# A change to a kernel

A Trainium2 kernel in raw Bass. Each change is traced through the code before it is run; then its result is given, and at the end why.

## The inputs

From the reference program:

~~~python
kernel_name = 'mk_audio_tower_d1_tok_audfeat1024_r4_b59509'
~~~

The reference program's inputs, by name, type and shape:

~~~text
x: float32 [64, 1, 750]
L0_tok_w1: float32 [32, 1, 15]
L0_tok_b1: float32 [32]
L0_tok_w2: float32 [64, 32, 7]
L0_tok_b2: float32 [64]
L0_tok_w3: float32 [256, 64, 9]
L0_tok_b3: float32 [256]
L0_tok_w4: float32 [256, 8, 3]
L0_tok_b4: float32 [256]
L0_tok_w5: float32 [256, 256, 1]
L0_tok_b5: float32 [256]
L0_tok_rope_freqs: float32 [8]
L0_tok_norm_w: float32 [256]
L0_attn_w_qkv: float32 [256, 3072]
L0_attn_w_out: float32 [1024, 256]
L0_attn_b_out: float32 [256]
L0_attn_ln_gamma: float32 [256]
L0_attn_ln_beta: float32 [256]
L0_ffn_Wg: float32 [256, 8]
L0_ffn_W1: float32 [8, 256, 512]
L0_ffn_W2: float32 [8, 512, 256]
~~~

## The kernel

This version passes the check below. Parts that the changes do not touch are left out, as marked.

~~~python
from contextlib import ExitStack
import concourse.bass as bass
from concourse import mybir
F32 = mybir.dt.float32
F32R = mybir.dt.float32r
BF16 = mybir.dt.bfloat16
ALU = mybir.AluOpType
ACT = mybir.ActivationFunctionType
AX = mybir.AxisListType
P = 128
CLIPS = 64
FRAMES = 5
DIM = 256
KC = DIM // P
# ... lines 15 to 17 left out
EXPERTS, HIDDEN = 8, 512
HK = HIDDEN // P
# ... lines 20 to 23 left out
STACKS = -(-GROUPS // Q4)
SLOTS = STACKS * P
# ... lines 26 to 42 left out
BANK = 512
# ... lines 44 to 46 left out
PAIR_COUNT = HC // 2
UNITS = STACKS * PAIR_COUNT
# ... lines 49 to 56 left out
TURN_BANK = (0, 0, 5)
ORDER = ((0, 0), (0, 1), (0, 2), (1, 0), (1, 1), (1, 2), (2, 0), (2, 1), (3, 0), (3, 1), (2, 2), (3, 2))
UP_BANK = (1, 2, 3, 0)
ACC_BANK = (4, 6)
SHARE_BANK = (7, 5)
FINAL_BANK = (1, 2, 3)
REAL = CLIPS * FRAMES
# ... lines 64 to 70 stand in the diff
PIECE = ECOLS // PIECES
SCALE = float(HEAD_DIM) ** -0.5
PI = 3.14159265358979
TWO_PI_HI, TWO_PI_MID, TWO_PI_LO = 6.28125, 1.9353071693331003e-03, 1.025271e-11
ROUNDER = 12582912.0
LN_EPS, RMS_EPS, ATT_EPS, TOP_EPS = 1e-5, 1e-8, 1e-6, 1e-8
COL_B1, COL_B2, COL_B3, COL_B4, COL_FRAME, COL_FREQ, COL_PHASE, COL_SIGN, SMALL = 0, 1, 2, 4, 6, 7, 39, 71, 103
# ... lines 78 to 81 left out
def build(nc, xw, small, w2, w3, w45, rows, consts, w_qkv, w_out, W1, W2, out):
    with ExitStack() as ctx:
        def sb(name, shape, dt=F32, life=ctx):
            return life.enter_context(nc.sbuf_tensor(name, shape, dt))
        def sem(name):
            return ctx.enter_context(nc.semaphore(name))
# ... lines 88 to 136 left out
        table = sb("table", [P, 32])
        x5 = sb("x5", [P, STACKS, DIM])
        ropa = sb("ropa", [P, STACKS, DIM])
        ropb = sb("ropb", [P, STACKS, DIM])
        h = sb("h", [P, STACKS, DIM])
        xn = sb("xn", [P, STACKS, DIM])
        power = sb("power", [P, STACKS])
# ... lines 144 to 149 stand in the diff
        xT_lo = sb("xT_lo", [P, KC, SLOTS], F32R)
        hb = sb("hb", [P, STACKS, DIM])
        cos_n, sin_n = hb[:, 0, :], hb[:, 1, :]
        bout_hi = hb[:, 2, :].bitcast(F32R)
        prob = sb("prob", [P, DEPTH, Q4 * 2, 32])
        probT = sb("probT", [P, DEPTH, Q4 * 2, 32])
        smax = sb("smax", [P, DEPTH, Q4 * 2])
        ssum = sb("ssum", [P, DEPTH, Q4 * 2])
        gate_hi = sb("gate_hi", [P, KC, EXPERTS], F32R)
        gate_lo = sb("gate_lo", [P, KC, EXPERTS], F32R)
# ... lines 160 to 173 left out
        ps = ctx.enter_context(nc.psum_tensor("ps", [P, 8, BANK], F32))
# ... lines 175 to 180 left out
        pad_zero, edge_zero = sem("pad_zero"), sem("edge_zero")
        table_n, eps_ready = sem("table_n"), sem("eps_ready")
        const_ready, prob_zero = sem("const_ready"), sem("prob_zero")
        conv1_mm, conv1_act = sem("conv1_mm"), sem("conv1_act")
        conv2_mm, conv2_act = sem("conv2_mm"), sem("conv2_act")
        conv3_mm, conv3_act = sem("conv3_mm"), sem("conv3_act")
        conv4_mm, conv4_act = sem("conv4_mm"), sem("conv4_act")
# ... lines 188 to 193 stand in the diff
        stat_ready = [None] + [sem(f"stat_ready{i}") for i in range(1, 4)]
        mv_ready = [None] + [sem(f"mv_ready{i}") for i in range(1, 4)]
        h_ready = sem("h_ready")
        xn_ready, xT_mm, xT_high, xT_low = sem("xn_ready"), sem("xT_mm"), sem("xT_high"), sem("xT_low")
        raw_low_pool = sem("raw_low_pool")
        qkv_high, qkv_low, qkv_low_pool = sem("qkv_high"), sem("qkv_low"), sem("qkv_low_pool")
        proj_mm, proj_out = sem("proj_mm"), sem("proj_out")
# ... lines 201 to 207 left out
        gate_mm, g_step, g_exp, den_ready = sem("gate_mm"), sem("g_step"), sem("g_exp"), sem("den_ready")
# ... lines 209 to 213 left out
        spread_mm, share_out = sem("spread_mm"), sem("share_out")
        acc_out, final_mm, final_dve, final_act = sem("acc_out"), sem("final_mm"), sem("final_dve"), sem("final_act")
        stored, stored_act = sem("stored"), sem("stored_act")
        def v(s, *halves):
            return ("project", [("v", s, half) for half in halves])
        def qk(p, first=0, end=4):
            return ("project", [(kind, hc) for hc in (2 * p, 2 * p + 1) for kind in "qk"][first:end])
# ... lines 221 to 227 stand in the diff
        first_unit = [ORDER.index((0, s)) for s in range(STACKS)]
        last_unit = [ORDER.index((PAIR_COUNT - 1, s)) for s in range(STACKS)]
        items = [it for what, some in plan if what == "project" for it in some]
        item_at = {it: i for i, it in enumerate(items)}
        def proj_bank(i):
            last = i - (len(items) - len(LAST_PROJ_BANK))
            return LAST_PROJ_BANK[last] if last >= 0 else PROJ_BANK + i % PROJ_BANKS
# ... lines 235 to 238 left out
        def slot_free(engine, it):
            p = it[1] // 2
            if p >= 2:
                engine.wait_ge(score_mm, max(u for u in range(UNITS) if ORDER[u][0] == p - 2) + 1)
        piece_order = [4, 5, 0, 2, 1, 3]
        def piece_of(it):
            if it[0] == "v":
# ... lines 246 to 255 stand in the diff
                late_after[e] += [(e + 2, 2), (e + 2, 3)]
            if e >= 2 and e + 3 < EXPERTS:
                late_after[e] += [(e + 4, 0), (e + 4, 1)]
        def late_with(n):
            some, m = late_after[n // HK], n % HK + len(late_after[n // HK]) - HK
            return some[m:m + 1] if m >= 0 else []
        split_order = [it for some in (*split_after.values(), *late_first.values(), *late_after.values()) for it in some]
        def for_pool(j, piece):
            return (j, piece) not in by_dve
        high_at = {it: i + 1 for i, it in enumerate(split_order)}
        low_at = {it: sum(for_pool(*o) == for_pool(*it) for o in split_order[:i + 1])
# ... lines 267 to 281 left out
        def up_at(n):
            return ps[:, UP_BANK[n % HK], 0:REAL]
        def share_ps(e):
            return ps[:, SHARE_BANK[e % 2], 0:REAL]
        def square_at(n):
            return up_at(n) if n >= AHEAD * HK else relu[:, n, :]
        def parts_ready(pe, e, part):
            for piece in (2 * part, 2 * part + 1):
                pe.wait_ge(raw_high, high_at[e + 1, piece])
                pe.wait_ge(raw_low_pool if for_pool(e + 1, piece) else raw_low, low_at[e + 1, piece])
# ... lines 292 to 294 left out
        def product(pe, dst, pairs, start=True, stop=True):
            for i, ((w_hi, w_lo), (x_hi, x_lo)) in enumerate(pairs):
                pe.matmul(dst, w_hi, x_hi, start=(start and i == 0), stop=False)
                pe.matmul(dst, w_hi, x_lo, start=False, stop=False)
                last = pe.matmul(dst, w_lo, x_hi, start=False, stop=(stop and i == len(pairs) - 1))
            return last
        def product_high(pe, dst, pairs):
            for i, ((w_hi, w_lo), (x_hi, x_lo)) in enumerate(pairs):
                pe.matmul(dst, w_hi, x_hi, start=(i == 0), stop=False)
                pe.matmul(dst, w_hi, x_lo, start=False, stop=False)
        def product_rest(pe, dst, pairs):
            for i, ((w_hi, w_lo), (x_hi, x_lo)) in enumerate(pairs):
                last = pe.matmul(dst, w_lo, x_hi, start=False, stop=(i == len(pairs) - 1))
            return last
# ... lines 309 to 316 left out
        def _(sp):
# ... lines 318 to 324 left out
            def load_qkv(some):
                for i in some:
# ... lines 327 to 337 left out
            for j in range(EXPERTS + 1):
# ... lines 339 to 341 left out
                elif j > RAW_SLOTS:
                    if j == RAW_SLOTS + 1:
                        sp.wait_ge(s_turn, UNITS)
                    for piece in range(PIECES):
                        it = (j - RAW_SLOTS, piece)
                        sp.wait_ge(raw_high, high_at[it])
                        sp.wait_ge(raw_low_pool if for_pool(*it) else raw_low, low_at[it])
# ... lines 349 to 364 left out
        def _(pe):
            def keep_warm(n, bank, columns=BANK):
                for _ in range(n):
                    pe.matmul(ps[:, bank, 0:columns], zeros[:, 0:P], zeros[:, 0:columns], start=True, stop=True)
            pe.wait_ge(zeros_ready, 1)
            keep_warm(WARM[0], 7)
# ... lines 371 to 380 left out
            def bias(s):
                pe.matmul(ps[:, CONV5_BANK[s], 0:DIM], ones_s[:], b5_s[:], start=True, stop=False)
            keep_warm(WARM[1], 6)
# ... lines 384 to 397 left out
            bias(2)
# ... lines 399 to 419 left out
            for s in (0, 1):
                bias(s)
            pe.wait_ge(conv4_act, KC)
            for s in range(STACKS):
                for k in range(KC):
                    mm = pe.matmul(ps[:, CONV5_BANK[s], 0:DIM], h4[:, k, P * s:P * (s + 1)], w5_s[:, k, :],
                                   start=False, stop=(k == KC - 1))
                mm.then_inc(conv5_mm, 1)
            def turn(n, s, bank):
                pe.wait_ge(xn_ready, STACKS * n + s + 1)
                for k in range(KC):
                    mm = pe.transpose(ps[:, bank, P * k:P * (k + 1)], xn[:, s, P * k:P * (k + 1)], ident_s)
                mm.then_inc(xT_mm, 1)
            def split_ready(n):
                pe.wait_ge(xT_high, n)
                pe.wait_ge(xT_low, n)
            def copied(i):
                pe.wait_ge(proj_out, i + 1)
                if items[i][0] == "k":
                    pe.wait_ge(k_rest, k_count(i))
            def project(some):
                for it in some:
                    i = item_at[it]
                    piece = piece_order.index(piece_of(it)) + 1
                    pe.wait_ge(qkv_high, piece)
                    pe.wait_ge(qkv_low, piece)
# ... lines 446 to 449 left out
                    if it[0] == "v":
                        _, s, half = it
                        at = 2 * INNER + half * BANK
                        pairs = [((xT_hi[:, k, P * s:P * (s + 1)], xT_lo[:, k, P * s:P * (s + 1)]),
                                  (qkv_hi[:, k, at:at + BANK], qkv_lo[:, k, at:at + BANK])) for k in range(KC)]
                        pe.wait_ge(xT_high, s + 1)
                        product_high(pe, ps[:, bank, :], pairs)
                        pe.wait_ge(xT_low, s + 1)
                        mm = product_rest(pe, ps[:, bank, :], pairs)
                    else:
                        at = (0 if it[0] == "q" else INNER) + it[1] * P
                        mm = product(pe, ps[:, bank, 0:TOK],
                                     [((qkv_hi[:, k, at:at + P], qkv_lo[:, k, at:at + P]),
                                       (moving(xT_hi, k), moving(xT_lo, k))) for k in range(KC)])
# ... lines 464 to 500 left out
            def out_project(u):
                s, p, quads = unit_of(u)
                dst = ps[:, OUT_BANK[s], 0:DIM]
                if u == first_unit[s]:
                    if s == 0:
                        pe.wait_ge(wout_ready, PIECES)
                        pe.wait_ge(bout_ready, 4)
                    copied(max(i for i in range(len(items)) if proj_bank(i) == OUT_BANK[s]))
                    pe.matmul(dst, ones_rl[:], bout_rl[:], start=True, stop=False)
                pe.wait_ge(att_high, u + 1)
                pe.wait_ge(att_low, u + 1)
                a = slice(P * s, P * (s + 1))
                mm = product(pe, dst, [((att_hi[:, hc, a], att_lo[:, hc, a]), (wout_hi[:, hc, :], wout_lo[:, hc, :]))
                                       for hc in (2 * p, 2 * p + 1)], start=False, stop=(u == last_unit[s]))
                if u == last_unit[s]:
                    mm.then_inc(out_mm, 1)
            pe.wait_ge(ld_consts, 16)
            keep_warm(WARM[2], 6)
            turn(0, 0, 0)
            keep_warm(WARM[3], 6)
            def fill(steps):
                for what, arg in steps:
                    if what == "turn 1":
                        turn(0, arg, arg)
                    elif what == "out":
                        out_project(arg)
                    else:
                        if arg[0][0] != "v":
                            split_ready(STACKS)
                        project(arg)
            fill(before_units)
            for u in range(UNITS):
                scores(u)
                fill(fill_a[u])
# ... lines 535 to 541 stand in the diff
                    pe.wait_ge(out_read, 1)
                at, real = TILE * s, min(TILE, REAL - TILE * s)
                whole, rest = divmod(real, GT)
                for m in range(KC):
                    dst, src = ps[:, ACC_BANK[m], :], h[:, s, P * m:P * (m + 1)]
                    if s == 0:
                        pe.matmul(dst[:, 0:REAL], zeros[:, 0:P], zeros[:, 0:REAL], start=True, stop=False)
                    pe.matmul(dst[:, at:at + GT * whole], src, ident_s.rearrange("p (g t) -> p g t", t=32)[:, 0:whole, 0:GT],
                              start=False, stop=False, skip_group_check=True)
# ... lines 551 to 565 stand in the diff
                for m in some:
                    n = HK * e + m
                    if HK <= n <= AHEAD * HK + HK - 1:
                        pe.wait_ge(relu_out, n - HK + 1)
                    elif n >= HK:
                        pe.wait_ge(hid_low, n - HK + 1)
                    pairs = []
                    for k in range(KC):
                        at = k * HIDDEN + P * m
                        pairs.append(((exp_hi[:, slot, at:at + P], exp_lo[:, slot, at:at + P]),
                                      (xT_hi[:, k, first:end], xT_lo[:, k, first:end])))
# ... lines 577 to 587 stand in the diff
                    mm = pe.transpose(ps[0:2 * EXPERTS, SHARE_BANK[1], TILE * s:TILE * (s + 1)],
                                      croot_rl[0:TILE, s, :].bitcast(F32), ident_s[0:TILE, 0:TILE])
                mm.then_inc(root_turned, 1)
            def spread(e):
                pe.wait_ge(spread_ready, 1)
                if e == 0:
                    pe.wait_ge(sel_ready, 1)
# ... lines 595 to 599 left out
            def down(e, m, some=range(HK)):
# ... lines 601 to 603 left out
                for k in some:
# ... lines 605 to 610 left out
                    dst = ps[:, ACC_BANK[m], 0:REAL]
# ... lines 612 to 615 left out
                    if k == HK - 1:
                        mm.then_inc(down_mm, 1)
            def turn_out(m):
                pe.wait_ge(acc_out, m + 1)
                for i in range(STACKS):
                    n = min(P, REAL - P * i)
                    mm = pe.transpose(ps[0:n, FINAL_BANK[i], P * m:P * (m + 1)], acc_s[:, m, P * i:P * i + n], ident_s)
# ... lines 623 to 640 stand in the diff
            turn_roots()
            up(1, range(2, HK))
            spread(0)
            spread(1)
            up(2)
            down(0, 0)
            down(0, 1)
            spread(2)
            for e in range(1, EXPERTS - 1):
                down(e, 0)
                down(e, 1)
                if e + 2 < EXPERTS:
                    spread(e + 2)
                    up(e + 2)
# ... lines 655 to 660 left out
        def _(act):
# ... lines 662 to 667 left out
            for r in range(SETS):
# ... lines 669 to 675 left out
                if edge:
                    rows_, e = edge
                    act.activation(h1[rows_, at + e:at + e + CLIPS], ps[rows_, r, e:e + CLIPS], ACT.Gelu, bias=b1[rows_, :])
                act.activation(h1[:, at + lo:at + hi], ps[:, r, lo:hi], ACT.Gelu, bias=b1).then_inc(conv1_act, 1)
            act.wait_ge(pad_zero, 1)
            for c, (q0, q1) in enumerate(C2_PAIRS):
                act.wait_ge(conv2_mm, c + 1)
                at = PAD3 // 2 + q0
                act.activation(h2[:, at:at + q1 - q0, :].rearrange("p a b -> p (a b)"), ps[:, CONV2_BANK[c], 0:CLIPS * (q1 - q0)],
                               ACT.Gelu, bias=small_s[:, COL_B2:COL_B2 + 1]).then_inc(conv2_act, 1)
            act.wait_ge(angle, 8)
            act.activation(table[:], ang[:, 5, :], ACT.Sin).then_inc(sines, 1)
            for m in range(KC):
                act.wait_ge(conv3_mm, m + 1)
                act.activation(h3[:, m, 1:1 + FRAMES, :].rearrange("p a b -> p (a b)"), ps[:, 2 + m, 0:FRAMES * CLIPS],
                               ACT.Gelu, bias=small_s[:, COL_B3 + m:COL_B3 + m + 1]).then_inc(conv3_act, 1)
            act.wait_ge(pad_zero, 3)
            for m in range(KC):
                act.wait_ge(conv4_mm, m + 1)
                bias = small_s[:, COL_B4 + m:COL_B4 + m + 1]
# ... lines 696 to 698 left out
                act.activation(dst[:, 0:FULL_GROUPS, 0:GT].rearrange("p g (b t) -> p g b t", t=FRAMES),
                               src[:, 0:full, :].rearrange("p (g b) t -> p g b t", b=GROUP_CLIPS), ACT.Gelu, bias=bias)
                act.activation(dst[:, FULL_GROUPS, 0:REST_CLIPS * FRAMES].rearrange("p (b t) -> p b t", t=FRAMES),
                               src[:, full:CLIPS, :], ACT.Gelu, bias=bias).then_inc(conv4_act, 1)
# ... lines 703 to 708 left out
            def scaled(s):
                act.wait_ge(root[0], s + 1)
                act.wait_ge(rope_y, s + 1)
                act.activation(h[:, s, :], ropa[:, s, :], ACT.Copy, scale=rstd[:, 0, s:s + 1]).then_inc(h_ready, 1)
            def turned(n, s, bank):
                act.wait_ge(xT_mm, STACKS * n + s + 1)
                act.activation(turned_to(xT_hi, n, s), turned_ps(n, s, bank), ACT.Copy).then_inc(xT_high, 1)
            def copy_out(some):
                for it in some:
# ... lines 718 to 735 left out
            def exponentials(u):
                act.wait_ge(s_shift, u + 1)
                e = prob[:, u % DEPTH, :, 0:GT]
                act.activation(e, e, ACT.Exp, scale=SCALE).then_inc(s_exp, 1)
            def attended(u):
                act.wait_ge(pv_mm, u + 1)
                if u == 0:
                    act.wait_ge(att_zero, 1)
                dst, src = att_copy(att_hi, u)
                act.activation(dst, src, ACT.Copy).then_inc(att_high, 1)
            def split(j, piece):
                act.wait_ge(ld_raw[j % RAW_SLOTS], 32 * (j // RAW_SLOTS + 1))
                if j <= SPLIT_SLOTS:
                    act.wait_ge(proj_mm, len(items))
                elif piece < PIECES // 2:
                    act.wait_ge(up_mm, HK * (j - SPLIT_SLOTS))
                else:
                    act.wait_ge(down_mm, down_done(j - SPLIT_SLOTS - 1))
                a = slice(PIECE * piece, PIECE * (piece + 1))
                dst = exp_hi[:, (j - 1) % SPLIT_SLOTS, :]
                act.activation(dst[:, a], raw[:, j % RAW_SLOTS, a], ACT.Copy).then_inc(raw_high, 1)
            def follow(steps):
                for what, arg in steps:
                    if what == "project":
                        copy_out(arg)
                    elif what == "turn 1":
                        turned(0, arg, arg)
            turned(0, 0, 0)
            follow(before_units)
            for s in range(STACKS):
                scaled(s)
            for u in range(UNITS):
                exponentials(u)
                follow(fill_a[u])
# ... lines 770 to 779 stand in the diff
            act.activation(ghalf[0:TILE], logit[0:TILE], ACT.Exp, scale=0.5).then_inc(g_exp, 1)
            for n in range(AHEAD * HK):
                act.wait_ge(up_mm, n + 1)
                act.activation(relu[:, n, :], up_at(n), ACT.Relu).then_inc(relu_out, 1)
                for it in late_first.get(n, []):
                    split(*it)
            for e in range(EXPERTS):
                for m in range(HK):
# ... lines 788 to 793 left out
                    for it in late_with(n):
                        split(*it)
            for m in range(KC):
                act.wait_ge(down_mm, down_done(EXPERTS - 1) - KC + m + 1)
                act.activation(acc_s[:, m, :], ps[:, ACC_BANK[m], 0:REAL], ACT.Copy).then_inc(acc_out, 1)
# ... lines 799 to 803 left out
        def _(pool):
# ... lines 805 to 817 left out
            def inverse_root(kind, s, src, scale, eps):
                pool.tensor_scalar(var[:, kind, s:s + 1], src, scale, eps, ALU.mult, ALU.add).then_inc(rstd_var, 1)
                n_root[0] += 1
                pool.wait_ge(rstd_var, n_root[0])
                pool.tensor_tensor(rstd[:, kind, s:s + 1], var[:, kind, s:s + 1], power[:, 0:1], ALU.pow)\
                    .then_inc(root[kind], 1)
            def rms_root(s):
                inverse_root(0, s, ssq[:, s:s + 1], 1.0 / DIM, RMS_EPS)
            def joint_root(s):
                pool.wait_ge(squares, s + 1)
                pool.tensor_scalar(ssq[:, STACKS + s:STACKS + s + 1], ssq[:, s:s + 1], LN_EPS / DIM, LN_EPS * RMS_EPS,
                                   ALU.mult, ALU.add).then_inc(eps_ready, 1)
                pool.wait_ge(mv_ready[1], s + 1)
                pool.wait_ge(eps_ready, s + 1)
                pool.tensor_tensor(var[:, 1, s:s + 1], mv[:, 0, s, 1:2], ssq[:, STACKS + s:STACKS + s + 1], ALU.add)\
# ... lines 833 to 835 left out
                pool.tensor_tensor(rstd[:, 1, s:s + 1], var[:, 1, s:s + 1], power[:, 0:1], ALU.pow).then_inc(root[1], 1)
            def ln_root(kind, s):
                pool.wait_ge(mv_ready[kind], s + 1)
                inverse_root(kind, s, mv[:, kind - 1, s, 1:2], 1.0, ATT_EPS if kind == 2 else LN_EPS)
# ... lines 840 to 865 left out
            for s in range(STACKS):
                pool.tensor_tensor(hb[:, s, :], h[:, s, :], rows_s[:, ROW_BETA, :], ALU.add).then_inc(hb_ready, 1)
            def normed(u):
                pool.wait_ge(s_inv, u + 1)
                e = prob[:, u % DEPTH, :, 0:GT]
                pool.tensor_tensor(e, e, ssum[:, u % DEPTH, :, None].broadcast_to([P, Q4 * 2, GT]), ALU.mult)\
                    .then_inc(s_norm, 1)
            def split(j, piece):
                a = slice(PIECE * piece, PIECE * (piece + 1))
                slot = (j - 1) % SPLIT_SLOTS
                pool.wait_ge(raw_high, high_at[j, piece])
                pool.tensor_tensor(exp_lo[:, slot, a], raw[:, j % RAW_SLOTS, a], exp_hi[:, slot, a].bitcast(F32),
                                   ALU.subtract).then_inc(raw_low_pool, 1)
            def split_out(piece):
                a = slice(PIECE * piece, PIECE * (piece + 1))
# ... lines 881 to 883 left out
                pool.wait_ge(wout_high, piece + 1)
                pool.tensor_tensor(lo[:, a], raw[:, 0, a], hi[:, a].bitcast(F32), ALU.subtract).then_inc(wout_ready, 1)
            for u in range(UNITS):
                normed(u)
                if u < PIECES:
                    split_out(u)
# ... lines 890 to 906 stand in the diff
                for j, piece in late_after[e]:
                    split(j, piece)
        @block.vector
        def _(dve):
            dve.memset(zeros[:], 0.0).then_inc(zeros_ready, 1)
            edge = CLIPS * (BLOCKS - 1)
# ... lines 913 to 923 left out
            angle_step(dve.tensor_scalar(ang[:, 0, :], small_s[:, COL_FREQ:COL_FREQ + 32],
                                         small_s[:, COL_FRAME:COL_FRAME + 1], None, ALU.mult))
            angle_step(dve.tensor_tensor(ang[:, 1, :], ang[:, 0, :], phase, ALU.add))
            angle_step(dve.tensor_scalar(ang[:, 2, :], ang[:, 1, :], 1.0 / (2 * PI), ROUNDER, ALU.mult, ALU.add))
            angle_step(dve.tensor_scalar(ang[:, 2, :], ang[:, 2, :], ROUNDER, None, ALU.subtract))
            angle_step(dve.scalar_tensor_tensor(out=ang[:, 3, :], in0=ang[:, 2, :], scalar=-TWO_PI_HI, in1=ang[:, 0, :],
                                                op0=ALU.mult, op1=ALU.add))
            angle_step(dve.scalar_tensor_tensor(out=ang[:, 4, :], in0=ang[:, 2, :], scalar=-TWO_PI_MID, in1=ang[:, 3, :],
                                                op0=ALU.mult, op1=ALU.add))
            angle_step(dve.tensor_tensor(ang[:, 3, :], ang[:, 4, :], phase, ALU.add))
# ... lines 934 to 948 left out
            dve.tensor_tensor(table[:], table[:], small_s[:, COL_SIGN:COL_SIGN + 32], ALU.mult).then_inc(table_ready, 1)
            dve.wait_ge(table_ready, 1)
            dve.wait_ge(ld_norm, 16)
            for part, at in ((cos_n, 0), (sin_n, 16)):
                dve.tensor_tensor(part.rearrange("p (h d) -> p h d", d=16), table[:, None, at:at + 16].broadcast_to([P, 16, 16]),
                                  rows_s[:, ROW_NORM, :].rearrange("p (h d) -> p h d", d=16), ALU.mult).then_inc(table_n, 1)
# ... lines 955 to 958 left out
            def rope_products(s):
# ... lines 960 to 962 left out
                dve.tensor_tensor(ropa[:, s, :], x5[:, s, :], cos_n, ALU.mult).then_inc(rope_part, 1)
                x, b, sn = (v[:].rearrange("p (h d) -> p h d", d=16) for v in (x5[:, s, :], ropb[:, s, :], sin_n))
                for i in range(2):
                    dve.tensor_tensor(b[:, :, i::2], x[:, :, 1 - i::2], sn[:, :, i::2], ALU.mult).then_inc(rope_part, 1)
            def rope_sum(s):
                dve.wait_ge(rope_part, 3 * (s + 1))
                dve.tensor_tensor(ropa[:, s, :], ropa[:, s, :], ropb[:, s, :], ALU.add).then_inc(rope_y, 1)
            def moments(kind, s, src, ready, count):
# ... lines 971 to 973 left out
                dve.bn_aggr(mv[:, kind - 1, s, :], stats[:, s, :]).then_inc(mv_ready[kind], 1)
            def normalize(kind, s):
                src = ropa if kind == 1 else h
                dve.wait_ge(root[kind], s + 1)
                dve.wait_ge(mv_ready[kind], s + 1)
                dve.tensor_scalar(xn[:, s, :], src[:, s, :], mv[:, kind - 1, s, 0:1], rstd[:, kind, s:s + 1],
                                  ALU.subtract, ALU.mult).then_inc(xn_ready, 1)
            def turned(n, s, bank):
                dve.wait_ge(xT_high, STACKS * n + s + 1)
                dve.tensor_tensor(turned_to(xT_lo, n, s), turned_ps(n, s, bank), turned_to(xT_hi, n, s).bitcast(F32),
                                  ALU.subtract).then_inc(xT_low, 1)
# ... lines 985 to 988 left out
            normalize(1, 0)
            rope_sum(1)
            moments(1, 1, ropa, rope_y, 2)
            turned(0, 0, 0)
            rope_products(2)
            normalize(1, 1)
            rope_sum(2)
            moments(1, 2, ropa, rope_y, 3)
            turned(0, 1, 1)
            normalize(1, 2)
            turned(0, 2, 2)
# ... lines 1000 to 1002 left out
            def k_copy(steps):
                for it in (it for what, some in steps if what == "project" for it in some if it[0] == "k"):
# ... lines 1005 to 1016 left out
            dve.tensor_copy(gate_hi[:], gate_s).then_inc(gate_split, 1)
            dve.wait_ge(gate_split, 1)
            dve.tensor_tensor(gate_lo[:], gate_s, gate_hi[:].bitcast(F32), ALU.subtract).then_inc(gate_split, 1)
# ... lines 1020 to 1032 left out
            def sums(u):
                dve.wait_ge(s_exp, u + 1)
                dve.tensor_reduce(ssum[:, u % DEPTH], prob[:, u % DEPTH, :, 0:GT], AX.X, ALU.add).then_inc(s_sum, 1)
# ... lines 1036 to 1044 left out
            def attended(u):
                dve.wait_ge(att_high, u + 1)
                (dst, src), (hi, _) = att_copy(att_lo, u), att_copy(att_hi, u)
                dve.tensor_tensor(dst, src, hi.bitcast(F32), ALU.subtract).then_inc(att_low, 1)
            def split(j, piece):
                dve.wait_ge(raw_high, high_at[j, piece])
                a = slice(PIECE * piece, PIECE * (piece + 1))
                dst, hi = exp_lo[:, (j - 1) % SPLIT_SLOTS, :], exp_hi[:, (j - 1) % SPLIT_SLOTS, :]
                dve.tensor_tensor(dst[:, a], raw[:, j % RAW_SLOTS, a], hi[:, a].bitcast(F32), ALU.subtract)\
                   .then_inc(raw_low, 1)
            def out_stats(s):
                if s == 0:
                    dve.wait_ge(ld_rows, 16)
                dve.wait_ge(out_mm, s + 1)
                dve.bn_stats(stats[:, s, :], ps[:, OUT_BANK[s], 0:DIM]).then_inc(stat_ready[2], 1)
            def out_mean(s):
                dve.wait_ge(stat_ready[2], s + 1)
                dve.bn_aggr(mv[:, 1, s, :], stats[:, s, :]).then_inc(mv_ready[2], 1)
            def centred(s):
                dve.wait_ge(mv_ready[2], s + 1)
                dve.scalar_tensor_tensor(out=ropa[:, s, :], in0=ps[:, OUT_BANK[s], 0:DIM], scalar=mv[:, 1, s, 0:1],
                                         in1=rows_s[:, ROW_GAMMA, :], op0=ALU.subtract, op1=ALU.mult).then_inc(out_read, 1)
            def residual(s):
                dve.wait_ge(out_read, s + 1)
                dve.wait_ge(root[2], s + 1)
                dve.wait_ge(hb_ready, s + 1)
                dve.scalar_tensor_tensor(out=h[:, s, :], in0=ropa[:, s, :], scalar=rstd[:, 2, s:s + 1],
                                         in1=hb[:, s, :], op0=ALU.mult, op1=ALU.add).then_inc(h_ready, 1)
# ... lines 1073 to 1112 stand in the diff
            def gate():
                n_gate = [0]
                def step(ins):
                    n_gate[0] += 1
                    ins.then_inc(g_step, 1)
                    dve.wait_ge(g_step, n_gate[0])
                def wide(x):
                    return x[0:TILE, :, None].broadcast_to([TILE, STACKS, EXPERTS])
                logits = ps[0:TILE, SHARE_BANK[0], 0:STACKS * EXPERTS].rearrange("p (s e) -> p s e", s=STACKS)
                exps = gprob[0:TILE, :, 0:EXPERTS]
                dve.wait_ge(gate_mm, STACKS)
                step(dve.tensor_reduce(gmax[0:TILE], logits, AX.X, ALU.max))
                step(dve.tensor_tensor(logit[0:TILE], logits, wide(gmax), ALU.subtract))
                dve.wait_ge(g_exp, 1)
                for s in range(STACKS):
                    dve.max(gtop[0:TILE, s, :], gprob[0:TILE, s, 0:EXPERTS])
                step(dve.tensor_reduce(gsum[0:TILE], exps, AX.X, ALU.add))
                step(dve.scalar_tensor_tensor(out=gden[0:TILE, 1, :], in0=gsum[0:TILE], scalar=TOP_EPS,
                                              in1=gtop[0:TILE, :, 0], op0=ALU.mult, op1=ALU.add))
                dve.tensor_tensor(gden[0:TILE, 0, :], gden[0:TILE, 1, :], gtop[0:TILE, :, 1], ALU.add).then_inc(den_ready, 1)
                step(dve.tensor_copy(gfind[0:TILE, :, 0:2], gtop[0:TILE, :, 0:2]))
                for s in range(STACKS - 1):
                    dve.match_replace(gleft[0:TILE, s, :], gfind[0:TILE, s, :], gprob[0:TILE, s, :], -2.0)
                step(dve.match_replace(gleft[0:TILE, STACKS - 1, :], gfind[0:TILE, STACKS - 1, :],
                                       gprob[0:TILE, STACKS - 1, :], -2.0))
                dve.wait_ge(g_exp, 2)
                step(dve.scalar_tensor_tensor(out=ghalf[0:TILE], in0=gleft[0:TILE, :, 0:EXPERTS], scalar=-1.5,
                                              in1=ghalf[0:TILE], op0=ALU.is_lt, op1=ALU.mult))
                dve.wait_ge(root_ready, 1)
                step(dve.tensor_tensor(croot[0:TILE], ghalf[0:TILE],
                                       gden[0:TILE, 1, :, None].broadcast_to([TILE, STACKS, EXPERTS]), ALU.mult))
            def rise(n):
                if n < AHEAD * HK:
                    dve.wait_ge(relu_out, n + 1)
                    dve.wait_ge(spread_mm, n // HK + 1)
                    dve.tensor_tensor(relu[:, n, :], share_ps(n // HK), relu[:, n, :], ALU.mult).then_inc(relu_done, 1)
# ... lines 1149 to 1158 left out
                dve.scalar_tensor_tensor(out=relu[:, n % (2 * HK), :], in0=up_at(n), scalar=0.0, in1=share[:, e % 2, :],
                                         op0=ALU.max, op1=ALU.mult).then_inc(relu_done, 1)
            def low_part(n):
                dve.wait_ge(sq_done, n + 1)
                dve.wait_ge(hid_high, n + 1)
                if n >= 2 * HK:
                    dve.wait_ge(down_mm, down_done(n // HK - 2))
                dve.tensor_tensor(hid_lo[:, n % (2 * HK), :], square_at(n), hid_hi[:, n % (2 * HK), :].bitcast(F32),
                                  ALU.subtract).then_inc(hid_low, 1)
            gate()
            dve.tensor_copy(croot_rl[0:TILE, :, 0:EXPERTS], croot[0:TILE]).then_inc(root_split, 1)
# ... lines 1170 to 1183 stand in the diff
                low_part(n)
                rise(n + 2)
                low_part(n + 1)
                rise(n + 3)
                low_part(n + 2)
                low_part(n + 3)
            for i in (0, 2):
# ... lines 1191 to 1194 left out
def kernel(**inputs):
# ... lines 1196 to 1203 left out
    before = S1 * (PER - 1) + PAD1
# ... lines 1205 to 1245 left out
    gate = a["L0_ffn_Wg"].reshape(KC, P, EXPERTS).transpose(1, 0, 2).reshape(P, -1)
    pick = np.zeros((P, EXPERTS), f)
    pick[:2 * EXPERTS] = np.tile(np.eye(EXPERTS, dtype=f), (2, 1))
    arrays["consts"] = np.concatenate([np.eye(P, dtype=f), mask_q, mask_k, gate, pick], 1)
# ... lines 1250 to 1261 left out
~~~

## The check

Each version is built for the chip and then run in the instruction-level simulator with its race detector on. The run must end, and the outputs must be finite and agree with the reference within bounds. A version can fail by a data race, a semaphore race, a deadlock, NaN or inf, wrong values, a read of memory that it has not written, or a refusal by the build. The simulator fills memory that was never written with NaN and refuses most reads of bytes that still belong to an earlier tile.

## Change 1, to the kernel above

~~~diff
--- before.py
+++ after.py
@@ -64,7 +64,7 @@
 TILE = GT * Q4
 AHEAD = 2
 WARM = (6, 5, 9, 2)
-TAIL_WARM = (2, 4, 2, 2)
+TAIL_WARM = (3, 2, 1)
 RAW_SLOTS, SPLIT_SLOTS = 4, 3
 ECOLS = KC * HIDDEN + HK * DIM
 PIECES = 4
@@ -144,6 +144,7 @@
         ssq = sb("ssq", [P, 2 * STACKS])
         var = sb("var", [P, 4, STACKS])
         rstd = sb("rstd", [P, 4, STACKS])
+        shifted = sb("shifted", [P, STACKS])
         stats = sb("stats", [P, STACKS, 6])
         mv = sb("mv", [P, 3, STACKS, 2])
         xT_hi = sb("xT_hi", [P, KC, SLOTS], F32R)
@@ -188,6 +189,7 @@
         conv5_mm, conv5_act = sem("conv5_mm"), sem("conv5_act")
         angle, sines, table_ready = sem("angle"), sem("sines"), sem("table_ready")
         gate_split, zeros_ready = sem("gate_split"), sem("zeros_ready")
+        mean_turned, shift_ready = sem("mean_turned"), sem("shift_ready")
         rope_part, rope_y = sem("rope_part"), sem("rope_y")
         squares, rstd_var = sem("squares"), sem("rstd_var")
         root = [sem(f"root{i}") for i in range(4)]
@@ -221,7 +223,7 @@
         before_units = [v(0, 0), ("turn 1", 1), v(0, 1), v(1, 0), ("turn 1", 2), v(1, 1), qk(0), v(2, 0)]
         fill_a = {0: [qk(1, 0, 1)], 1: [qk(1, 1, 3)], 2: [qk(1, 3, 4), v(2, 1)], 3: [qk(2, 0, 2)], 4: [qk(2, 2, 4)],
                   5: [qk(3, 0, 1), ("out", 0)], 6: [qk(3, 1, 3)], 7: [qk(3, 3, 4), ("out", 3)], 8: [("out", 1), ("out", 4)],
-                  9: [("out", 2), ("out", 6)], 10: [("out", 5), ("out", 7)], 11: [("out", 8)]}
+                  9: [("out", 2), ("out", 6)], 10: [("out", 5), ("out", 8)], 11: [("out", 7)]}
         fill_b = {u: [] for u in range(UNITS)}
         fill_b[UNITS - 1] = [("out", 9)]
         plan = before_units + [it for u in range(UNITS) for it in (*fill_a[u], *fill_b[u])]
@@ -246,10 +248,10 @@
                 return 4 + it[2]
             return (0 if it[0] == "q" else 2) + it[1] // 4
         split_after = {u: [] for u in range(UNITS)}
-        split_after[7], split_after[8], split_after[9] = [(1, 0), (1, 1)], [(2, 0), (2, 1), (3, 0)], [(1, 2), (1, 3), (3, 1)]
-        split_after[10], split_after[11] = [(2, 2), (2, 3)], [(3, 2), (3, 3)]
+        split_after[7], split_after[8], split_after[9] = [(1, 0), (1, 1)], [(2, 0), (2, 1)], [(3, 0), (1, 2)]
+        split_after[10], split_after[11] = [(3, 1), (2, 2)], [(1, 3), (2, 3), (3, 2), (3, 3)]
         late_first = {4: [(4, 0)], 5: [(4, 1)], 7: [(5, 0), (5, 1)]}
-        by_dve = [(1, 0), (2, 0), (3, 1), (2, 2), (2, 3), (5, 0)]
+        by_dve = [(3, 1), (2, 2), (2, 3), (5, 0)]
         late_after = {e: [] for e in range(EXPERTS)}
         for e in range(1, EXPERTS - 1):
             if e + 1 >= SPLIT_SLOTS:
@@ -535,7 +537,6 @@
                 if u >= 1:
                     pv(u - 1)
                 fill(fill_b[u])
-            keep_warm(TAIL_WARM[0], ACC_BANK[0])
             def add_residual(s):
                 pe.wait_ge(h_ready, STACKS + s + 1)
                 if s == 0:
@@ -551,15 +552,15 @@
                     if rest:
                         pe.matmul(dst[:, at + GT * whole:at + real], src, ident_s[:, 32 * whole:32 * whole + rest],
                                   start=False, stop=False, skip_group_check=True)
+            out_project(UNITS - 2)
             pv(UNITS - 1)
-            out_project(UNITS - 2)
+            keep_warm(TAIL_WARM[0], ACC_BANK[0])
+            out_project(UNITS - 1)
             add_residual(0)
-            out_project(UNITS - 1)
             add_residual(1)
             turn(1, 0, TURN_BANK[0])
             pe.wait_ge(out_read, 2)
             keep_warm(TAIL_WARM[1], SHARE_BANK[0])
-            split_ready(STACKS + 1)
             def up(e, some=range(HK), first=0, end=REAL):
                 parts_ready(pe, e, 0)
                 slot = e % SPLIT_SLOTS
@@ -577,11 +578,16 @@
                     mm = product(pe, ps[:, UP_BANK[m], first:end], pairs)
                     if end == REAL:
                         mm.then_inc(up_mm, 1)
-            def gate(s):
+            def gate_pairs(s):
                 a = slice(TILE * s, TILE * (s + 1))
-                product(pe, ps[0:TILE, SHARE_BANK[0], EXPERTS * s:EXPERTS * (s + 1)],
-                        [((xT_hi[:, k, a], xT_lo[:, k, a]), (gate_hi[:, k, :], gate_lo[:, k, :]))
-                         for k in range(KC)]).then_inc(gate_mm, 1)
+                return (ps[0:TILE, SHARE_BANK[0], EXPERTS * s:EXPERTS * (s + 1)],
+                        [((xT_hi[:, k, a], xT_lo[:, k, a]), (gate_hi[:, k, :], gate_lo[:, k, :])) for k in range(KC)])
+            def gate_high(s):
+                pe.wait_ge(xT_high, STACKS + s + 1)
+                product_high(pe, *gate_pairs(s))
+            def gate_rest(s):
+                pe.wait_ge(xT_low, STACKS + s + 1)
+                product_rest(pe, *gate_pairs(s)).then_inc(gate_mm, 1)
             def turn_roots():
                 pe.wait_ge(root_split, 2)
                 for s in range(STACKS):
@@ -623,18 +629,18 @@
                     if m == KC - 1:
                         mm.then_inc(final_mm, 1)
             pe.wait_ge(gate_split, 2)
-            gate(0)
-            up(0, range(0, 1), 0, TILE)
+            gate_high(0)
+            add_residual(2)
+            gate_rest(0)
+            turn(1, 1, TURN_BANK[1])
             keep_warm(TAIL_WARM[2], UP_BANK[2])
-            turn(1, 1, TURN_BANK[1])
-            add_residual(2)
-            keep_warm(TAIL_WARM[3], UP_BANK[2])
             pe.wait_ge(out_read, STACKS)
             turn(1, 2, TURN_BANK[2])
-            split_ready(STACKS + 2)
-            gate(1)
-            split_ready(STACKS + 3)
-            gate(2)
+            gate_high(1)
+            up(0, range(0, 1), 0, TILE)
+            gate_rest(1)
+            gate_high(2)
+            gate_rest(2)
             up(0, range(0, 1), TILE, REAL)
             up(0, range(1, HK))
             up(1, range(0, 2))
@@ -770,10 +776,17 @@
                 if u >= 1:
                     attended(u - 1)
                 follow(fill_b[u])
+                if u == UNITS - 1:
+                    attended(u)
                 for j, piece in split_after[u]:
                     split(j, piece)
-            attended(UNITS - 1)
+            def normalized(s):
+                act.wait_ge(shift_ready, s + 1)
+                act.activation(xn[:, s, :], h[:, s, :], ACT.Identity, bias=shifted[:, s:s + 1], scale=rstd[:, 3, s:s + 1])\
+                   .then_inc(xn_ready, 1)
             for s in range(STACKS):
+                if s < STACKS - 1:
+                    normalized(s)
                 turned(1, s, TURN_BANK[s])
             act.wait_ge(g_step, 2)
             act.activation(gprob[0:TILE, :, 0:EXPERTS], logit[0:TILE], ACT.Exp).then_inc(g_exp, 1)
@@ -890,17 +903,24 @@
                 for j, piece in split_after[u - 1] if 8 <= u <= 10 else []:
                     if for_pool(j, piece):
                         split(j, piece)
+            def shift_by_mean(s):
+                pool.wait_ge(mv_ready[3], s + 1)
+                pool.tensor_scalar(var[:, 0, s:s + 1], mv[:, 2, s, 0:1], -1.0, 0.0, ALU.mult, ALU.add).then_inc(mean_turned, 1)
+                ln_root(3, s)
+                pool.wait_ge(mean_turned, s + 1)
+                pool.wait_ge(root[3], s + 1)
+                pool.tensor_tensor(shifted[:, s:s + 1], var[:, 0, s:s + 1], rstd[:, 3, s:s + 1], ALU.mult).then_inc(shift_ready, 1)
             ln_root(2, 0)
             ln_root(2, 1)
-            ln_root(3, 0)
-            ln_root(3, 1)
+            shift_by_mean(0)
             ln_root(2, 2)
+            shift_by_mean(1)
             ln_root(3, 2)
             pool.wait_ge(den_ready, 1)
             pool.tensor_tensor(gden[0:TILE, 1, :], gden[0:TILE, 0, :], power[0:TILE, 0:1].broadcast_to([TILE, STACKS]), ALU.pow)\
                 .then_inc(root_ready, 1)
             pool.wait_ge(root_split, 2)
-            for j, piece in (it for some in (split_after[11], *late_first.values()) for it in some):
+            for j, piece in (it for some in (*(split_after[u] for u in (10, 11)), *late_first.values()) for it in some):
                 if for_pool(j, piece):
                     split(j, piece)
             for e in range(EXPERTS):
@@ -1073,40 +1093,37 @@
             def residual_moments(s):
                 moments(3, s, h, h_ready, STACKS + s + 1)
             for u in range(UNITS):
+                if u >= 9:
+                    attended(u - 2)
                 top(u)
                 shift(u)
                 if u >= 1:
                     turn_probs(u - 1)
-                if u >= 2:
+                if 2 <= u < 9:
                     attended(u - 2)
-                if u == UNITS - 1:
-                    out_stats(0)
                 sums(u)
                 inverse(u)
                 k_copy(fill_a[u])
-                for j, piece in split_after[u - 1] if 8 <= u <= 10 else []:
-                    if not for_pool(j, piece):
-                        split(j, piece)
-            out_mean(0)
+                if u == UNITS - 2:
+                    out_stats(0)
+                    out_mean(0)
             centred(0)
+            attended(UNITS - 2)
             turn_probs(UNITS - 1)
-            attended(UNITS - 2)
             out_stats(1)
             out_mean(1)
+            centred(1)
             residual(0)
+            attended(UNITS - 1)
             residual_moments(0)
-            centred(1)
-            attended(UNITS - 1)
             residual(1)
-            residual_moments(1)
-            normalize(3, 0)
             out_stats(2)
             out_mean(2)
             centred(2)
-            turned(1, 0, TURN_BANK[0])
+            residual_moments(1)
             residual(2)
             residual_moments(2)
-            normalize(3, 1)
+            turned(1, 0, TURN_BANK[0])
             normalize(3, 2)
             turned(1, 1, TURN_BANK[1])
             turned(1, 2, TURN_BANK[2])
@@ -1170,14 +1187,13 @@
             dve.wait_ge(root_split, 1)
             dve.tensor_tensor(croot_rl[0:TILE, :, EXPERTS:], croot[0:TILE],
                               croot_rl[0:TILE, :, 0:EXPERTS].bitcast(F32), ALU.subtract).then_inc(root_split, 1)
-            for j, piece in split_after[10]:
-                split(j, piece)
+            for j, piece in (*split_after[10], *split_after[11]):
+                if (j, piece) in by_dve[:2]:
+                    split(j, piece)
             dve.wait_ge(root_turned, 1)
             dve.tensor_copy(spread_in[0:2 * EXPERTS, 0:REAL], ps[0:2 * EXPERTS, SHARE_BANK[1], 0:REAL]).then_inc(spread_ready, 1)
-            for some in late_first.values():
-                for j, piece in some:
-                    if not for_pool(j, piece):
-                        split(j, piece)
+            for j, piece in by_dve[2:]:
+                split(j, piece)
             for n in range(0, HK * EXPERTS, HK):
                 rise(n)
                 rise(n + 1)
~~~

### Trace

1. The hunks in order:
 - `TAIL_WARM` shrinks to three entries.
 - A new buffer `shifted` [128,3] and new semaphores `mean_turned`, `shift_ready` are added.
 - `fill_a` swaps `out 7` and `out 8`; `split_after` and `by_dve` are re-dealt.
 - The PE tail is reordered: `out_project(10)`, `pv(11)`, warm matmuls in bank 4, `out_project(11)`, residuals.
 - `gate` is split into `gate_high` and `gate_rest` (bank 7), and the turns and `up(0)` around it move.
 - ACT takes `attended(11)` earlier and gains `normalized(s)` for s = 0, 1, which writes `xn` and increments `xn_ready`.
 - Pool gains `shift_by_mean`, and its late split list widens to units 10 and 11.
 - The DVE unit loop and tail are reordered; `normalize(3, 0)` and `normalize(3, 1)` go, `normalize(3, 2)` stays. Its late splits are regrouped.

2. Split bookkeeping. Does each consumer order match `high_at` and `low_at`? ACT runs `split_after[u]` by rising u, then `late_first`, which is the order of `split_order`. The DVE pieces in that order are (3,1), (2,2), (2,3), (5,0). The loop over units 10 and 11 filtered by `by_dve[:2]` issues (3,1), (2,2), and `by_dve[2:]` issues (2,3), (5,0). Pool takes units 7 to 9 inside its loop, then 10 and 11, where (1,3), (3,2), (3,3) are its own, then the first late pieces. The counts agree. `up(1, range(0, 2))` needs (2,0), (2,1), which Pool makes in its u=9 trip. `up(2)` needs (3,1), which DVE makes before `spread_ready`, and `up(2)` follows `spread(1)`. These close.

3. Output projection. `ORDER` gives unit 8 = (3,0), 9 = (3,1), 10 = (2,2), 11 = (3,2). New PE order: out 5, out 8 at u=10; out 7, then `pv(10)`, out 9 at u=11; then out 10, `pv(11)`, out 11. `last_unit` is 8, 9, 11, so `out_mm` rises for s = 0, 1, 2 in order. Out 7 precedes out 9 in stack 1, as it must.

4. Can DVE and PE block each other here? At u=10 PE waits `att_low` 9 for out 8. DVE begins u=10 with `attended(8)`, fed by `pv(8)` in PE's u=9 trip and by ACT's `attended(8)` after `exponentials(9)`. DVE then reaches `out_stats(0)` at the end of u=10, needing of PE's output projections only out 8. At u=11 DVE begins with `attended(9)`, fed by `pv(9)`, which PE issues after out 8. Out 10 needs `attended(10)`, placed after `centred(0)`. Out 11 needs `attended(11)`, after `residual(0)`, whose `root[2]` comes from Pool's `ln_root(2, 0)`. No cycle appears.

5. Warm matmuls in bank 4 now follow `pv(11)`. Could they destroy an unread result? The `pv` bank lines are left out. In the earlier order `add_residual(0)` wrote bank 4 after `h_ready` 4, while DVE's `attended(11)` still came later, so a `pv(11)` result in bank 4 would already have been overwritten. Nothing points to a new conflict there.

6. Gate in bank 7. The Trainium skill's PSUM page says a first matmul clears the written bits of its whole bank over the quadrants it writes. `gate_high(0)` opens, `gate_rest(0)` finishes, and only then does `gate_high(1)` open; likewise for 2. Matmuls between them go to banks 4, 6, 0, 3, 5 and 1. No open group in bank 7 loses its bits. `turn(1, 1, 0)` overwrites bank 0 after `gate_high(0)` saw `xT_high` 4 and `gate_rest(0)` saw `xT_low` 4, so both readers of the first turn are finished.

7. Pool chain. `shift_by_mean(s)` writes `var[:, 0, s]` = −mean and increments `mean_turned`; `ln_root(3, s)` fills `rstd[:, 3, s]`; both counts are waited for, then `shifted` = −mean·rstd and `shift_ready`. The ACT operation `Identity(h·rstd + shifted)` equals the removed formula. All operands are SBUF and [P,1] where needed. `h[:, s]` is covered because `mv_ready[3]` follows the residual. Pool's `ln_root(2, 2)` stands before `shift_by_mean(1)`, and DVE's `out_mean(2)` does not wait on the latter. This closes.

8. `xn_ready` now has two writers in its second round. PE waits in `turn`:
 `pe.wait_ge(xn_ready, STACKS * n + s + 1)`, so 4, 5, 6 for s = 0, 1, 2 with n = 1. Round 0 brings the count to 3 from DVE. Then ACT adds for stacks 0 and 1, and DVE adds for stack 2.
 The value 4: can DVE's stack 2 arrive first? DVE does `turned(1, 0)` before `normalize(3, 2)`, waiting `xT_high` 4, which ACT produces after PE's `turn(1, 0)`, itself after `normalized(0)`. The wait for 4 closes.

9. The value 5: what orders ACT's `normalized(1)` against DVE's `normalize(3, 2)`? ACT after `turned(1, 0)` waits `shift_ready` 2, then writes `xn[:, 1, :]` with `.then_inc(xn_ready, 1)`. DVE after `turned(1, 0)` waits `root[3]` 3 and `mv_ready[3]` 3. `root[3]` 3 comes from Pool's `ln_root(3, 2)`, behind `shift_by_mean(1)` on Pool, but that orders only Pool's own work; Pool waits on nothing from `normalized(1)`. `mv_ready[3]` 3 is DVE's own. `xT_high` 4 is raised before `normalized(1)` begins. In the other direction ACT waits on nothing that `normalize(3, 2)` raises. The two increments are unordered.

10. Could PE's earlier instructions order them? Before `turn(1, 1)`, PE passes `xT_high` 4, `h_ready` 6 and `xT_low` 4; none follows ACT's second normalization. So `xn_ready` can become 5 through DVE's stack 2 while `xn[:, 1, :]` is still being written. PE would then transpose the old or half-written stack 1. In the removed code all three increments were issued by DVE, so the count named the stack. The Trainium skill's overview says engines synchronize only through semaphores, so likely timing gives no order.

11. Weighing. Splits, projection order, bank 7 and the Pool chain close. The fault met is the wait for `xn_ready` 5, which either ACT's second increment or DVE's increment can satisfy. The consequent unordered read of `xn[:, 1, :]` is the same defect seen as a data race, but the ambiguous wait is its cause and is met at the semaphore. The forecast is a semaphore race on `xn_ready`.

Verdict before the run: it fails with a semaphore race (chance of passing: 8 in 100).

### Result

The version failed with a semaphore race.

~~~text
SemaphoreRace: DVE (I-2770) increments semaphore 159:xn_ready from 5 to 6 and is not ordered after PE (I-1116)'s wait for it >= 5, which can be met by Activation (I-2020) (incremented it to 5) and also by this update: on hardware the wait may pass after either.
~~~

## Trying a fix

Step 9 found this fault: DVE (I-2770) is `normalize(3, 2)`, unordered after Activation (I-2020), `normalized(1)`, while PE (I-1116) waits for `xn_ready` >= 5. DVE's increment needs an order after Activation's; a wait on that same semaphore supplies it before the only DVE normalization left in this round.

~~~diff
--- before.py
+++ after.py
@@ -1125,4 +1125,5 @@
             residual_moments(2)
             turned(1, 0, TURN_BANK[0])
+            dve.wait_ge(xn_ready, STACKS + 2)
             normalize(3, 2)
             turned(1, 1, TURN_BANK[1])
~~~

With the wait, only Activation can bring `xn_ready` to 5, and DVE's increment to 6 is ordered after it. No cycle appears: `normalized(1)` needs `shift_ready` 2, fed by DVE's earlier `out_mean(2)` and `residual_moments(1)`, and Activation's `turned(1, 0)`, which DVE already awaits. The risk left is a second fault in the reordered projection or splits, whose bank lines are partly left out. Chance of passing: 85 in 100.

The patched version passed the check.

The run confirms that the added wait removes the reported race; the patched version was not run on a chip. The patch cures the fault: PE's wait for 5 can no longer be met by DVE. It gives up the overlap of `normalize(3, 2)` with `normalized(1)`, although stack 2 needs nothing of stack 1. Another place to mend is the `.then_inc(xn_ready, 1)` of `normalized`, with a semaphore of ACT's own; `turn` would then have to wait for that semaphore for stacks 0 and 1 of this round, and for `xn_ready` 4 for stack 2.

## Why change 1 failed

For a wait for at least a count, an increment that it did not count, and that is large enough to meet it in place of a counted one, is safe only when ordered after the wait, or after the increments that the wait counted. DVE's increment for stack 2 had neither order. Before the change DVE issued all three normalizations of the round, so its program order made each count name its stack.

A chip would be exposed too: the Trainium skill's overview says that engines synchronize only through semaphores, so PE could transpose `xn[:, 1, :]` before ACT has written it (not run).

The trace in hindsight. The forecast was right. Step 9 decided it, with step 10 excluding an order through PE. Step 8's closing of the value 4 stands.

Step 5 lacked the left-out lines for the `pv` banks, but its argument from the earlier order holds for `pv(11)`: that version passed although `add_residual(0)` could write bank 4 before DVE's `attended(11)`. The patched version passed with the warm matmuls, splits and Pool chain untouched by the repair, so the simulator finds no fault in them; the chip is not settled by that.

To carry over. When part of a counted sequence moves to another engine that raises the same semaphore, check, for each value waited on, that every increment not meant to count toward that value is ordered after that wait or after the increments that the wait counts; otherwise the count no longer names the item.
